# A change to a kernel

A Trainium2 kernel in Tile for eight cores. Each change is traced through the code before it is run; then its result is given, and at the end why.

## The inputs

From the reference program:

~~~python
kernel_name = 'mk_seq_preln_d2_jaxref_r8_324883'
~~~

The reference program's inputs, by name, type and shape, before any split over the cores:

~~~text
L0_attn_x: bfloat16 [2, 1024, 256]
L0_attn_W_attn: bfloat16 [256, 768]
L0_attn_W_proj: bfloat16 [256, 256]
L0_attn_lambda_q1: bfloat16 [256]
L0_attn_lambda_k1: bfloat16 [256]
L0_attn_lambda_q2: bfloat16 [256]
L0_attn_lambda_k2: bfloat16 [256]
L0_ffn_W_syn: bfloat16 [1024, 256]
L0_ffn_b_syn: bfloat16 [1024]
L0_ffn_W_out: bfloat16 [256, 1024]
L0_ffn_b_out: bfloat16 [256]
L0_ffn_gamma: bfloat16 [256]
L0_ffn_beta: bfloat16 [256]
L1_attn_Wq: bfloat16 [256, 2048]
L1_attn_Wk: bfloat16 [256, 2048]
L1_attn_Wv: bfloat16 [256, 2048]
L1_attn_Wo: bfloat16 [2048, 256]
L1_attn_bo: bfloat16 [256]
L1_ffn_w1: bfloat16 [256, 256]
L1_ffn_w3: bfloat16 [256, 256]
L1_ffn_w2: bfloat16 [256, 256]
L1_ffn_wr: bfloat16 [8, 256]
~~~

## The kernel

This version passes the check below. Parts that the changes do not touch are left out, as marked.

~~~python
import ml_dtypes
import numpy as np
import concourse.bass as bass
import concourse.tile as tile
from concourse import mybir
BF = mybir.dt.bfloat16
F32 = mybir.dt.float32
ALU = mybir.AluOpType
ACT = mybir.ActivationFunctionType
AX = mybir.AxisListType
LAM_INIT = 0.2
EPS = 1e-5
AIM = 93.5
GAIN3 = 0.6
ZAIM = 1.33
DENS = 1024 * 0.1647
GROUP = [list(range(8))]
def input_shard_spec():
    return {"L0_attn_x": ("core_a", None, None)}
def _consts():
    ident = np.eye(128, dtype=np.float32)
    sel = np.zeros((2, 2, 2, 128, 128), np.float32)
# ... lines 23 to 57 left out
def kernel(tc, ins, outs):
# ... lines 59 to 66 left out
    PE, V, S, G = nc.tensor, nc.vector, nc.scalar, nc.gpsimd
    pid_v = nc.vector.partition_id()
    b4_v = nc.vector.snap((pid_v // 4) * 4)
    with tc.sbuf_pool(name="sb", bufs=1) as sb, tc.sbuf_pool(name="wk", bufs=2) as wk, \
            tc.psum_pool(name="ps", bufs=2) as ps:
        def ps_s(dt=F32, w=1024):
            return ps.tile([128, w], dt, name="s", tag="s", bufs=2)
        def ps_t(dt=F32, w=512):
            return ps.tile([128, w], dt, name="t", tag="t", bufs=3)
        def ps_o(dt=F32, w=512):
            return ps.tile([128, w], dt, name="o", tag="o", bufs=1)
        def ps_m(dt=F32, w=512):
            return ps.tile([128, w], dt, name="m", tag="t", bufs=3)
        ET = mybir.EngineType
# ... lines 81 to 83 left out
        xb = sb.tile([128, 8, 256], BF, name="xb", tag="J4")
        idb = sb.tile([128, 128], BF, name="idb")
# ... lines 86 to 90 left out
        cb = sb.tile([128, bfc_np.shape[1]], BF, name="cb")
        fc = sb.tile([128, fc_np.shape[1]], F32, name="fc")
        lamv = sb.tile([128, 4, 2], BF, name="lamv")
# ... lines 94 to 98 left out
        wst = sb.tile([128, 2, 192], BF, name="wst")
        wa = ins["L0_attn_W_attn"].rearrange("(k p) n -> p k n", p=128)
        for k in range(2):
            nc.scalar.dma_start(out=wst[:, k, 0:128].rearrange("p (g c) -> p g c", g=4),
                                in_=wa[:, k, 0:512].rearrange("p (g c) -> p g c", g=4)[:, :, bass.ds(j_a * 32, 32)])
        nc.scalar.dma_start(out=wst[:, :, 128:192], in_=wa[:, :, bass.ds(j_a * 64 + 512, 64)])
        pid_s = nc.sync.partition_id()
        j_s = nc.sync.snap(pid_s % 4)
        nc.sync.dma_start(out=cb[:], in_=bfc_d[:])
        wsw = sb.tile([128, 4096], BF, name="wsw", tag="W8")
# ... lines 109 to 112 left out
        bm = sb.tile([128, 2], F32, name="bm")
        nc.sync.dma_start(out=bm[:], in_=bm_d[bass.ds(pid_s, 1)].rearrange("o p c -> (o p) c"))
        xo = sb.tile([128, 2, 256], BF, name="xo")
        nc.sync.dma_start(out=xo[:], in_=x[0, bass.ds(j_s * 256, 256), :].rearrange("(t p) e -> p t e", p=128))
        wpj = sb.tile([128, 2, 256], BF, name="wpj")
        nc.sync.dma_start(out=wpj[:], in_=ins["L0_attn_W_proj"].rearrange("(k p) n -> p k n", p=128))
        bs8 = sb.tile([128, 8], BF, name="bs8")
        nc.sync.dma_start(out=bs8[:], in_=ins["L0_ffn_b_syn"].rearrange("(p c) -> p c", c=8))
        bsr = sb.tile([64, 1024], BF, name="bsr")
# ... lines 122 to 124 left out
        w132 = sb.tile([128, 3, 2, 256], BF, name="w132")
        for i, n in enumerate(("w1", "w3", "w2")):
            nc.sync.dma_start(out=w132[:, i], in_=ins["L1_ffn_" + n].rearrange("(t p) d -> p t d", p=128))
        wr = sb.tile([8, 256], BF, name="wr")
        nc.sync.dma_start(out=wr[:], in_=ins["L1_ffn_wr"][:])
        vecs = sb.tile([128, 4, 256], BF, name="vecs")
        for i, n in enumerate(("L0_ffn_b_out", "L0_ffn_gamma", "L0_ffn_beta", "L1_attn_bo")):
            nc.sync.dma_start(out=vecs[:, i, :], in_=ins[n][:].partition_broadcast(128))
        wqkv = sb.tile([128, 3, 2, 2048], BF, name="wqkv")
        for i, n in enumerate(("Wk", "Wv", "Wq")):
            nc.sync.dma_start(out=wqkv[:, i], in_=ins["L1_attn_" + n].rearrange("(k p) n -> p k n", p=128))
        hsel = sb.tile([128, 1024], BF, name="hsel")
        nc.sync.dma_start(out=hsel[:], in_=hs_d[:])
        wo = sb.tile([128, 16, 256], BF, name="wo")
        nc.sync.dma_start(out=wo[:], in_=ins["L1_attn_Wo"].rearrange("(k p) n -> p k n", p=128))
        ident = idb[:]
        def sel(q, p, l):
            o = 128 * (1 + q * 4 + p * 2 + l)
            return cb[:, o:o + 128]
        identf = fc[:, 3:131]
        onesm = sb.tile([128, 128], BF, name="onesm")
        V.memset(onesm[:], 1.0 / 256)
        onesf = sb.tile([128, 128], F32, name="onesf")
        V.memset(onesf[:], 1.0)
        epst = sb.tile([128, 1], F32, name="epst")
        V.memset(epst[:], EPS)
        onesb5 = onesm[:].unsqueeze(1).to_broadcast([128, 4, 128])
        def busy(n):
            wp = ps_t()
            for i in range(n):
                PE.matmul(wp[:].rearrange("p (a b) -> p a b", a=4), onesm[:], onesb5, start=True, stop=True)
        busy(6)
        zt, qbz = [], []
        for i in range(2):
            z_ = sb.tile([128, 2, 2, 64], BF, name=f"ztile{i}")
            G.memset(z_[:], 0.0)
            zt.append(z_)
            b_ = sb.tile([128, 2, 128], BF, name=f"qbz{i}")
            qbz.append(b_)
        kvbd = [sb.tile([128, 8, 128], BF, name=f"kvbd{c}") for c in range(2)]
        ksb = sb.tile([128, 16, 2], BF, name="ksb")
        onesb = sb.tile([128, 1], BF, name="onesb")
        G.memset(onesb[:], 1.0)
        vaug = sb.tile([128, 8, 4, 17], BF, name="vaug")
        G.memset(vaug[:, :, :, 16:17], 1.0)
        xT = sb.tile([128, 2, 1024], BF, name="xT", tag="E4")
        st = sb.tile([128, 8, 6], F32, name="st")
        mv = sb.tile([128, 8, 2], F32, name="mv")
        r8 = sb.tile([128, 8], F32, name="r8")
        mps = ps_o()
        wc = sb.tile([128, 2, 192], F32, name="wc")
        whi = sb.tile([128, 2, 192], BF, name="whi")
        wlo = sb.tile([128, 2, 192], BF, name="wlo")
        tps = []
        for hf in range(2):
            tp = ps_t(BF, 1024)
            tps.append(tp)
            for t in range(4):
                for k in range(2):
                    PE.transpose(tp[:, (k * 4 + t) * 128:(k * 4 + t + 1) * 128],
                                 xb[:, 4 * hf + t, k * 128:(k + 1) * 128], ident)
        for k in range(2):
            PE.matmul(mps[:, 0:192], onesm[:], wst[:, k, :], start=k == 0, stop=k == 1)
        def stats(t):
            V.bn_stats(st[:, t, :], xb[:, t, :])
        def r_half(h):
            S.activation(r8[:, 4 * h:4 * h + 4], mv[:, 4 * h:4 * h + 4, 1], ACT.Ln, bias=epst[:])
            S.activation(r8[:, 4 * h:4 * h + 4], r8[:, 4 * h:4 * h + 4], ACT.Exp, scale=-0.5)
        def xT_half(h):
            S.copy(xT[:, :, h * 512:(h + 1) * 512], tps[h][:].rearrange("p (k q) -> p k q", k=2))
        lp = wk.tile([128, 2, 2], F32, name="lp")
        G.tensor_tensor(lp[:], lamv[:, 0:4:2, :], lamv[:, 1:4:2, :], ALU.mult)
        lr = wk.tile([128, 2], F32, name="lr")
        G.tensor_tensor(lr[:], lp[:, :, 0], lp[:, :, 1], ALU.add)
        lps = ps_t()
        PE.matmul(lps[:, 0:2], onesf[:], lr[:], start=True, stop=True)
        le = wk.tile([128, 2], F32, name="le")
        lam = wk.tile([128, 1], F32, name="lam")
        svec = sb.tile([128, 1], F32, name="svec")
        rbp = [ps_t() for h in range(2)]
        qk = [ps_s() for h in range(2)]
        def qk_mm(h):
            for n, (w, k) in enumerate(((whi, 0), (whi, 1), (wlo, 0), (wlo, 1))):
                PE.matmul(qk[h][:, 0:512], w[:, k, 0:128], xT[:, k, h * 512:(h + 1) * 512],
                          start=n == 0, stop=n == 3)
        def rb_mm(h):
            for t in range(4):
                PE.matmul(rbp[h][:, t * 128:(t + 1) * 128], r8[:, 4 * h + t:4 * h + t + 1].to_broadcast([128, 128]),
                          identf, start=True, stop=True)
# ... lines 214 to 219 left out
        S.activation(le[:], lps[:, 0:2], ACT.Exp)
        G.tensor_tensor(lam[:], le[:, 0:1], le[:, 1:2], ALU.subtract)
        G.tensor_scalar(lam[:], lam[:], LAM_INIT, None, ALU.add)
        G.tensor_tensor(svec[:], fc[:, 1:2], lam[:], ALU.mult)
        G.tensor_tensor(svec[:], svec[:], fc[:, 0:1], ALU.add)
        stats(4)
        for k in range(2):
            V.tensor_tensor(wc[:, k, :], wst[:, k, :], mps[:, 0:192], ALU.subtract)
        V.tensor_copy(whi[:], wc[:])
        stats(5)
        V.tensor_tensor(wlo[:], wc[:], whi[:], ALU.subtract)
        stats(6)
        stats(7)
# ... lines 233 to 236 left out
        rb = sb.tile([128, 1024], F32, name="rb", tag="B4")
        qkf = sb.tile([128, 1024], F32, name="qkf", tag="C4")
        qhi = sb.tile([128, 1024], BF, name="qhi", tag="Q2a")
        qlo = sb.tile([128, 1024], BF, name="qlo", tag="Q2b")
        def hs(h):
            return slice(h * 512, (h + 1) * 512)
        xT_half(1)
        S.activation(rb[:, hs(0)], rbp[0][:], ACT.Copy, scale=svec[:])
        V.tensor_tensor(qkf[:, hs(0)], qk[0][:, 0:512], rb[:, hs(0)], ALU.mult)
        r_half(1)
        S.copy(qhi[:, hs(0)], qkf[:, hs(0)])
        V.tensor_tensor(qlo[:, hs(0)], qkf[:, hs(0)], qhi[:, hs(0)], ALU.subtract)
        rb_mm(1)
        qk_mm(1)
        S.activation(rb[:, hs(1)], rbp[1][:], ACT.Copy, scale=svec[:])
        qa = [sb.tile([128, 1024], BF, name=f"qa{p}") for p in range(2)]
        ka = [sb.tile([128, 1024], BF, name=f"ka{p}") for p in range(2)]
        def expand(which, p, h, eng):
            dst = (qa, ka)[which][p]
            hs = slice(h * 512, (h + 1) * 512)
            e = ps_t()
            PE.matmul(e[:], sel(which, p, 0), qhi[:, hs], start=True, stop=False)
            PE.matmul(e[:], sel(which, p, 1), qlo[:, hs], start=False, stop=True)
            if eng is V:
                V.tensor_scalar(dst[:, hs], e[:], fc[:, 2:3] if which == 1 else 0.0, None, ALU.add)
            elif which == 1:
                S.activation(dst[:, hs], e[:], ACT.Identity, bias=fc[:, 2:3])
            else:
                S.copy(dst[:, hs], e[:])
        def v_proj():
            vps = ps_t()
            for t in range(8):
                for k in range(2):
                    PE.matmul(vps[:, t * 64:(t + 1) * 64], xT[:, k, t * 128:(t + 1) * 128], whi[:, k, 128:192],
                              start=k == 0, stop=k == 1)
            V.tensor_tensor(vaug[:, :, :, 0:16], vps[:].rearrange("p (t h d) -> p t h d", t=8, h=4),
                            r8[:].unsqueeze(2).unsqueeze(3).to_broadcast([128, 8, 4, 16]), ALU.mult)
        absum = sb.tile([128, 2], F32, name="absum")
        junk = sb.tile([128, 2048], BF, name="junk", tag="J4")
        sca = sb.tile([128, 2], F32, name="sca")
        thr = sb.tile([128, 2], F32, name="thr")
        nthr = sb.tile([128, 2], F32, name="nthr")
        tern = sb.tile([128, 4096], BF, name="tern", tag="T8")
        tsyn = tern[:, 0:2048]
        tout = tern[:, 2048:4096]
        ta = sb.tile([128, 2048], BF, name="ta", tag="D4")
        tb = sb.tile([128, 2048], BF, name="tb", tag="C4")
        def scales_a():
            S.activation(junk[:], wsw[:, 0:2048], ACT.Abs, accum_out=absum[:, 0:1])
            S.activation(junk[:], wsw[:, 2048:4096], ACT.Abs, accum_out=absum[:, 1:2])
        def scales_b():
            aps = ps_o()
            PE.matmul(aps[:, 0:2], onesf[:], absum[:], start=True, stop=True)
            asb = wk.tile([128, 2], F32, name="asb")
            S.copy(asb[:], aps[:, 0:2])
            G.tensor_scalar(sca[:], asb[:], 1.0 / (1024 * 256), None, ALU.mult)
            G.tensor_scalar(thr[:], sca[:], 1e-8, 0.5, ALU.add, ALU.mult)
            G.tensor_scalar(nthr[:], thr[:], -1.0, None, ALU.mult)
            G.tensor_scalar(rs1[:], sca[:, 0:1], 1e-30, None, ALU.max)
        def ternary(c, lo, hi, eng):
            sl = slice(c * 2048 + lo, c * 2048 + hi)
            eng.tensor_scalar(ta[:, lo:hi], wsw[:, sl], thr[:, c:c + 1], None, ALU.is_gt)
            eng.tensor_scalar(tb[:, lo:hi], wsw[:, sl], nthr[:, c:c + 1], None, ALU.is_lt)
            eng.tensor_tensor(tern[:, sl], ta[:, lo:hi], tb[:, lo:hi], ALU.subtract)
        tsT = sb.tile([128, 2, 1024], BF, name="tsT", tag="E4")
        toT = sb.tile([128, 8, 256], BF, name="toT")
        def tern_T(c, q, tp):
            for i in range(4 * q, 4 * q + 4):
                if c == 0:
                    k, t = i // 8, i % 8
                    src = tsyn[:, t * 256 + k * 128:t * 256 + (k + 1) * 128]
                else:
                    n, t = i // 2, i % 2
                    src = tout[:, t * 1024 + n * 128:t * 1024 + (n + 1) * 128]
                o = (i * 128) % tp.shape[1]
                PE.transpose(tp[:, o:o + 128], src, ident)
        fst = sb.tile([128, 3], F32, name="fst")
        jk8 = sb.tile([128, 8], F32, name="jk8")
        bsc = sb.tile([64, 1024], F32, name="bsc", tag="B4")
        bhl = sb.tile([64, 1024], BF, name="bhl")
        ones1 = sb.tile([64, 128], BF, name="ones1")
        rs1 = sb.tile([128, 1], F32, name="rs1")
        t0 = sb.tile([128, 1], F32, name="t0")
        sig = sb.tile([128, 1], F32, name="sig0")
        base0 = sb.tile([128, 1], F32, name="base0")
        astep = sb.tile([128, 2], F32, name="astep")
        dstep3 = sb.tile([128, 1], F32, name="dstep3")
        dstep = sb.tile([128, 1], F32, name="dstep")
        def stats_a():
            V.reciprocal(rs1[:], rs1[:])
            G.memset(ones1[:], 1.0)
            V.tensor_scalar(jk8[:], bs8[:], rs1[:], 0.0, ALU.mult, ALU.add, accum_out=fst[:, 1:2])
            V.scalar_tensor_tensor(jk8[:], jk8[:], 1.0, jk8[:], ALU.mult, ALU.mult, accum_out=fst[:, 2:3])
        def bias_ops():
            hv = (slice(0, 512), slice(512, 1024))
            for h in hv:
                yield lambda: G.tensor_scalar(bsc[:, h], bsr[:, h], rs1[0:64, :], None, ALU.mult)
            yield lambda: G.tensor_copy(bhl[:], bsc[:])
            for h in hv:
                yield lambda: G.tensor_tensor(bhl[32:33, h], bsc[32:33, h], bhl[32:33, h], ALU.subtract)
        def stats_b(sp):
            f3 = sb.tile([128, 3], F32, name="f3")
            V.tensor_scalar(f3[:], sp[:, 0:3], 1.0 / 1024, None, ALU.mult)
            nv = sb.tile([128, 1], F32, name="nv")
            V.scalar_tensor_tensor(nv[:], f3[:, 1:2], f3[:, 1:2], f3[:, 2:3], ALU.mult, ALU.subtract)
            V.tensor_tensor(nv[:], f3[:, 0:1], nv[:], ALU.subtract)
            V.tensor_scalar(nv[:], nv[:], 1e-20, None, ALU.max)
            S.activation(sig[:], nv[:], ACT.Ln)
            S.activation(sig[:], sig[:], ACT.Exp, scale=0.5)
            return f3
        def stats_c(f3):
            V.scalar_tensor_tensor(t0[:], sig[:], ZAIM, f3[:, 1:2], ALU.mult, ALU.add)
            V.scalar_tensor_tensor(base0[:], sig[:], ZAIM - AIM / DENS, f3[:, 1:2], ALU.mult, ALU.add)
            V.tensor_scalar(dstep[:], sig[:], 1.0 / DENS, None, ALU.mult)
            V.tensor_scalar(dstep3[:], sig[:], GAIN3 / DENS, None, ALU.mult)
            V.tensor_scalar(astep[:, 0:1], sig[:], AIM / DENS, None, ALU.mult)
            V.tensor_scalar(astep[:, 1:2], sig[:], GAIN3 * AIM / DENS, None, ALU.mult)
        send = sb.tile([128, 8, 128], BF, name="send")
        recv = sb.tile([128, 8, 128], BF, name="recv")
        mxs, ops, pts = {}, {}, {}
        def s_tile(n):
            u, p, h = n // 4, (n // 2) % 2, n % 2
            if u == 0:
                p, h = h, p
            if n % 4 == 0:
                mxs[u] = wk.tile([128, 2, 2, 2], F32, name="mx", tag="mx", bufs=3)
            tl = ps_s()
            for a in range(2):
                PE.matmul(tl[:, a * 512:(a + 1) * 512], qa[p][64 * a:64 * a + 64, u * 128:(u + 1) * 128],
                          ka[p][64 * a:64 * a + 64, h * 512:(h + 1) * 512], start=True, stop=True)
            V.tensor_reduce(mxs[u][:, p, :, h], tl[:].rearrange("p (a k) -> p a k", a=2), AX.X, ALU.max, negate=True)
        def z_ops(u, pp_=slice(0, 2)):
            z_ = zt[u % 2]
            mx = mxs[u]
            mm = wk.tile([128, 2, 2], F32, name="mm", tag="mm")
            V.tensor_tensor(mm[:, pp_], mx[:, pp_, :, 0], mx[:, pp_, :, 1], ALU.min)
            G.tensor_copy(z_[:, pp_, :, 32], mm[:, pp_])
            G.tensor_tensor(z_[:, pp_, :, 33], mm[:, pp_], z_[:, pp_, :, 32], ALU.subtract)
        def z_mm(u, ps_=(0, 1)):
            z_ = zt[u % 2]
            us = slice(u * 128, (u + 1) * 128)
            m = ps_m()
            for p in ps_:
                ms = slice(p * 128, (p + 1) * 128)
                PE.matmul(m[:, ms], sel(0, p, 0), qhi[:, us], start=True, stop=False)
                PE.matmul(m[:, ms], sel(0, p, 1), qlo[:, us], start=False, stop=False)
                PE.matmul(m[:, ms], z_[:, p].rearrange("p a c -> p (a c)"), ident, start=False, stop=True)
            n = len(ps_)
            S.copy(qbz[u % 2][:, ps_[0]:ps_[0] + n, :],
                   m[:, ps_[0] * 128:(ps_[0] + n) * 128].rearrange("p (b q) -> p b q", b=n))
        def st_pair(i):
            u, p, c = i // 8, (i // 4) % 2, (i // 2) % 2
            tl = [ps_t(), ps_t()]
            for kk in range(4):
                kt = 4 * c + kk
                for a in range(2):
                    r_ = slice(64 * a, 64 * a + 64)
                    PE.matmul(tl[a][:, kk * 128:(kk + 1) * 128], ka[p][r_, kt * 128:(kt + 1) * 128],
                              qbz[u % 2][r_, p, :], start=True, stop=True)
            for a in range(2):
                pt = wk.tile([128, 512], BF, name="pt", tag="pt", bufs=4)
                S.activation(pt[:], tl[a][:], ACT.Exp)
                pts[i + a] = pt
        def pv(i):
            u, p, c, a = i // 8, (i // 4) % 2, (i // 2) % 2, i % 2
            h = 2 * p + a
            if i % 8 == 0:
                ops[u] = ps_o()
            for kk in range(4):
                PE.matmul(ops[u][:, h * 17:(h + 1) * 17], pts[i][:, kk * 128:(kk + 1) * 128],
                          vaug[:, 4 * c + kk, h, :], start=(i % 8 == 0 and kk == 0),
                          stop=(i % 8 == 7 and kk == 3), skip_group_check=True)
        osbs = {}
        def finish_a(u):
            osbs[u] = wk.tile([128, 4, 17], F32, name="osb", tag="osb")
            S.copy(osbs[u][:].rearrange("p h d -> p (h d)"), ops[u][:, 0:68])
        def finish_b(u):
            osb = osbs[u]
            rcm = wk.tile([128, 2, 4], F32, name="rcm")
            rc = wk.tile([128, 4], F32, name="rc")
            V.reciprocal(rc[:], osb[:, :, 16])
            G.tensor_tensor(rcm[:], bm[:].unsqueeze(2).to_broadcast([128, 2, 4]),
                            rc[:].unsqueeze(1).to_broadcast([128, 2, 4]), ALU.mult)
            s, c = u // 2, (u % 2) * 64
            for b in range(2):
                G.tensor_tensor(send[:, 4 * b + s, c:c + 64].rearrange("p (h d) -> p h d", h=4), osb[:, :, 0:16],
                                rcm[:, b, :].unsqueeze(2).to_broadcast([128, 4, 16]), ALU.mult)
# ... lines 424 to 427 left out
        expand(1, 0, 0, V)
        V.tensor_tensor(qlo[:, hs(1)], qkf[:, hs(1)], qhi[:, hs(1)], ALU.subtract)
        expand(0, 1, 0, S)
        expand(1, 1, 0, S)
        bops = bias_ops()
        zp = None
        for n in range(32 + 7):
            if n < 32:
                s_tile(n)
                if n == 29:
                    z_ops(7, slice(0, 1))
                elif n == 31:
                    z_ops(7, slice(1, 2))
                elif n % 4 == 3:
                    z_ops(n // 4)
# ... lines 443 to 493 left out
        def bias_mm(t):
            for h in range(2):
                PE.matmul(zp[t][:, h * 512:(h + 1) * 512], ones1[:], bhl[:, h * 512:(h + 1) * 512],
                          start=True, stop=False, skip_group_check=True)
# ... lines 498 to 505 left out
        with tc.collective(replica_groups=GROUP, shared_outs=[recv[:]], sems=1) as cc:
            (rs,) = cc.sems
            inc = cc.remote_dma_broadcast_einops(recv[:], send[:], remote_sem=rs, rearrange="R P S F -> S P R F")
            cc.wait_inc(rs, inc, acquire=[recv[:]])
        G.memset(kvbd[0][:], 0.0)
        G.memset(kvbd[1][:], 0.0)
        def rstd(r, var):
            S.activation(r, var, ACT.Ln, bias=epst[:])
            S.activation(r, r, ACT.Exp, scale=-0.5)
        def transp(dst, src, eng=None):
            tp = ps_t(BF, 1024)
            for k in range(2):
                for t in range(2):
                    PE.transpose(tp[:, (k * 2 + t) * 128:(k * 2 + t + 1) * 128], src[:, t, k * 128:(k + 1) * 128],
                                 ident)
            (eng or V.tensor_copy)(dst[:].rearrange("p a b -> p (a b)"), tp[:, 0:512])
        attT = sb.tile([128, 2, 256], BF, name="attT")
        x1 = sb.tile([128, 2, 256], F32, name="x1")
        xf = sb.tile([128, 2, 256], F32, name="xf")
        xfb = sb.tile([128, 2, 256], BF, name="xfb")
        xfT = sb.tile([128, 2, 256], BF, name="xfT")
        s6 = sb.tile([128, 2, 6], F32, name="s6")
        m2 = sb.tile([128, 2, 2], F32, name="m2")
        r2 = sb.tile([128, 2], F32, name="r2")
# ... lines 530 to 532 left out
        att = sb.tile([128, 2, 256], BF, name="att")
        for t in range(2):
            V.tensor_tensor(att[:, t, :].rearrange("p (j c) -> p j c", j=4), recv[:, 0:4, t * 64:(t + 1) * 64],
                            recv[:, 4:8, t * 64:(t + 1) * 64], ALU.add)
            tp = ps_t(BF, 1024)
            for k in range(2):
                PE.transpose(tp[:, k * 128:(k + 1) * 128], att[:, t, k * 128:(k + 1) * 128], ident)
            (V.tensor_copy if t == 1 else S.copy)(attT[:, :, t * 128:(t + 1) * 128],
                                                  tp[:, 0:256].rearrange("p (k q) -> p k q", k=2))
        for t in range(2):
            pp = ps_t()
            for k in range(2):
                PE.matmul(pp[:, 0:256], attT[:, k, t * 128:(t + 1) * 128], wpj[:, k, :], start=k == 0, stop=k == 1)
            V.tensor_tensor(x1[:, t, :], pp[:, 0:256], xo[:, t, :], ALU.add)
            V.bn_stats(s6[:, t, :], x1[:, t, :])
            V.bn_aggr(m2[:, t, :], s6[:, t, :])
            rstd(r2[:, t:t + 1], m2[:, t, 1:2])
        busy(5)
        for t in range(2):
            V.tensor_scalar(xfb[:, t, :], x1[:, t, :], m2[:, t, 0:1], r2[:, t:t + 1], ALU.subtract, ALU.mult)
            tp = ps_t(BF, 1024)
            for k in range(2):
                PE.transpose(tp[:, k * 128:(k + 1) * 128], xfb[:, t, k * 128:(k + 1) * 128], ident)
            (V.tensor_copy if t == 1 else S.copy)(xfT[:, :, t * 128:(t + 1) * 128],
                                                  tp[:, 0:256].rearrange("p (k q) -> p k q", k=2))
        for t in range(2):
            G.tensor_scalar(xf[:, t, :], x1[:, t, :], m2[:, t, 0:1], r2[:, t:t + 1], ALU.subtract, ALU.mult)
        G.tensor_tensor(xf[:], xf[:], vecs[:, 0, :].unsqueeze(1).to_broadcast([128, 2, 256]), ALU.add)
        stats_c(f3)
        for t in range(2):
# ... lines 563 to 566 left out
        zs = sb.tile([128, 2, 1024], F32, name="zs", tag="Q8")
        jv = sb.tile([128, 1024], BF, name="jv", tag="Q2a")
        js = sb.tile([128, 1024], BF, name="js", tag="Q2b")
        zm = sb.tile([128, 2, 1024], F32, name="zm", tag="A8")
        cand = sb.tile([128, 2, 72], F32, name="cand")
        m17 = sb.tile([128, 2, 17], F32, name="m17")
        cn = sb.tile([128, 2, 4], F32, name="cn")
        tt = sb.tile([128, 2, 3], F32, name="tt")
        ntt = sb.tile([128, 2, 3], F32, name="ntt")
        dd = sb.tile([128, 2, 3], F32, name="dd")
        thz = sb.tile([128, 2], F32, name="thz")
        zb = sb.tile([128, 2, 1024], BF, name="zb", tag="D4")
        for t in range(2):
            S.copy(zb[:, t, :], zp[t][:])
        for t in range(2):
            S.copy(zs[:, t, :], zp[t][:])
        def count(t, n, thr_):
            V.tensor_scalar(jv[:], zb[:, t, :], thr_, None, ALU.is_ge, ALU.add, accum_out=cn[:, t, n:n + 1])
        def step(t, n):
            base = base0[:] if n == 0 else dd[:, t, n - 1:n]
            V.tensor_scalar(tt[:, t, n:n + 1], cn[:, t, n:n + 1], dstep3[:] if n == 2 else dstep[:], base,
                            ALU.mult, ALU.add)
            if n < 2:
                V.tensor_scalar(dd[:, t, n:n + 1], tt[:, t, n:n + 1], astep[:, n:n + 1], None, ALU.subtract)
        hid = sb.tile([128, 2, 1024], BF, name="hid", tag="B4")
        hT = sb.tile([128, 8, 256], BF, name="hT", tag="C4")
        def segmax(t, g):
            V.max(cand[:, t, g * 8:(g + 1) * 8], zm[:, t, g * 128:(g + 1) * 128])
        def mask(t):
            if t == 1:
                G.tensor_tensor(zm[:, t, :], js[:], zs[:, t, :], ALU.mult)
                return
            V.scalar_tensor_tensor(zm[:, t, :], zs[:, t, :], tt[:, t, 2:3], zs[:, t, :], ALU.is_lt, ALU.mult)
        def exact(t):
            S.activation(js[:], zp[t][:], ACT.Sign, bias=tt[:, t, 2:3], scale=-1.0, accum_out=cn[:, t, 3:4])
        def pick_ops(t):
            yield lambda: V.max(m17[:, t, 1:9], cand[:, t, 0:64])
            yield lambda: V.tensor_scalar(dd[:, t, 2:3], cn[:, t, 3:4], 0.5, 102.0 - 512.0, ALU.mult, ALU.add)
            yield lambda: V.match_replace(zm[:, t, 0:64], m17[:, t, 1:9], cand[:, t, 0:64], 0.0)
            yield lambda: V.max(m17[:, t, 9:17], zm[:, t, 0:64])
            yield lambda: V.scalar_tensor_tensor(cand[:, t, 0:17], fc[:, 131:148], dd[:, t, 2:3], m17[:, t, :],
                                                 ALU.is_equal, ALU.mult, accum_out=thz[:, t:t + 1])
            yield lambda: V.tensor_scalar(thz[:, t:t + 1], thz[:, t:t + 1], 0.0, None, ALU.max)
        yps = {}
        def hid_T(t):
            yps[t] = ps_o() if t == 0 else ps_m()
            for h in range(2):
                tp = ps_s(BF, 2048)
                for n in range(4):
                    c = (4 * h + n) * 128
                    PE.transpose(tp[:, n * 128:(n + 1) * 128], hid[:, t, c:c + 128], ident)
                S.copy(hT[:, 4 * h:4 * h + 4, t * 128:(t + 1) * 128],
                       tp[:, 0:512].rearrange("p (n q) -> p n q", n=4))
            for n in range(8):
                PE.matmul(yps[t][:, 0:256], hT[:, n, t * 128:(t + 1) * 128], toT[:, n, :], start=n == 0, stop=n == 7)
        def make_hid(t):
            V.scalar_tensor_tensor(hid[:, t, :], zs[:, t, :], thz[:, t:t + 1], zs[:, t, :], ALU.is_ge, ALU.mult)
        x2 = sb.tile([128, 2, 256], F32, name="x2")
        hb = sb.tile([128, 2, 256], BF, name="hb")
        sc2 = sb.tile([128, 1], F32, name="sc2")
        G.tensor_tensor(sc2[:], sca[:, 0:1], sca[:, 1:2], ALU.mult)
        G.tensor_tensor(x1[:], x1[:], vecs[:, 2, :].unsqueeze(1).to_broadcast([128, 2, 256]), ALU.add)
        ys = [wk.tile([128, 256], F32, name="y", tag="y") for t in range(2)]
        def ln_stats(t, src):
            V.bn_stats(s6[:, t, :], src)
            V.bn_aggr(m2[:, t, :], s6[:, t, :])
            rstd(r2[:, t:t + 1], m2[:, t, 1:2])
        def y_a(t):
            V.scalar_tensor_tensor(ys[t][:], yps[t][:, 0:256], sc2[:], xf[:, t, :], ALU.mult, ALU.add)
            ln_stats(t, ys[t][:])
            V.scalar_tensor_tensor(ys[t][:], ys[t][:], m2[:, t, 0:1], vecs[:, 1, :], ALU.subtract, ALU.mult)
        def y_b(t):
            V.scalar_tensor_tensor(x2[:, t, :], ys[t][:], r2[:, t:t + 1], x1[:, t, :], ALU.mult, ALU.add)
            ln_stats(t, x2[:, t, :])
        def y_c(t):
            V.tensor_scalar(hb[:, t, :], x2[:, t, :], m2[:, t, 0:1], r2[:, t:t + 1], ALU.subtract, ALU.mult)
        def cnt(t, n):
            count(t, n, t0[:] if n == 0 else tt[:, t, n - 1:n])
        cnt(0, 0)
        step(0, 0)
        cnt(0, 1)
        cnt(1, 0)
        step(0, 1)
        step(1, 0)
        cnt(0, 2)
        cnt(1, 1)
        step(0, 2)
        exact(0)
        step(1, 1)
        mask(0)
        cnt(1, 2)
        segmax(0, 0)
        step(1, 2)
        exact(1)
        mask(1)
        for g in range(1, 8):
            segmax(0, g)
        for t in range(2):
            V.tensor_copy(m17[:, t, 0:1], tt[:, t, 2:3])
        for op in pick_ops(0):
            op()
        make_hid(0)
        hid_T(0)
        for g in range(8):
            segmax(1, g)
        for op in pick_ops(1):
            op()
        make_hid(1)
        y_a(0)
        hid_T(1)
        y_b(0)
        y_c(0)
        busy(14)
        y_a(1)
        y_b(1)
        y_c(1)
        hbT = sb.tile([128, 2, 256], BF, name="hbT")
        transp(hbT, hb)
        man.__exit__(None, None, None)
        man = tc.manual_schedule(engines={ET.PE, ET.Activation, ET.DVE})
        man.__enter__()
        kn = sb.tile([128, 2, 2048], BF, name="kn", tag="T8")
        vn = sb.tile([128, 2, 2048], BF, name="vn", tag="W8")
        qT = sb.tile([128, 16, 256], BF, name="qT", tag="Q8")
        def evac(dst, src, eng, relu):
            if eng is V:
                (V.tensor_scalar(dst, src, 0.0, None, ALU.max) if relu else V.tensor_copy(dst, src))
            else:
                S.activation(dst, src, ACT.Relu if relu else ACT.Copy)
        def unit(mode, fill, dst, relu):
            if mode == "t":
                for h in range(2):
                    tl = ps_t()
                    fill(h, tl[:])
                    evac(dst[:, h * 512:(h + 1) * 512], tl[:], V if h == 0 else S, relu)
            else:
                tl = ps_s()
                for h in range(2):
                    fill(h, tl[:, h * 512:(h + 1) * 512])
                evac(dst, tl[:], V if mode == "V" else S, relu)
        def proj(i, t, c, mode):
            def fill(h, o):
                cs = c * 1024 + h * 512
                for k in range(2):
                    PE.matmul(o, hbT[:, k, t * 128:(t + 1) * 128], wqkv[:, i, k, cs:cs + 512],
                              start=k == 0, stop=k == 1)
            unit(mode, fill, (kn, vn)[i][:, t, c * 1024:(c + 1) * 1024], i == 0)
        def qproj(g, mode):
            def fill(h, o):
                for i in range(2):
                    f = g * 4 + 2 * h + i
                    for k in range(2):
                        PE.matmul(o[:, i * 256:(i + 1) * 256], wqkv[:, 2, k, f * 128:(f + 1) * 128], hbT[:, k, :],
                                  start=k == 0, stop=k == 1)
            unit(mode, fill, qT[:, g * 4:(g + 1) * 4, :].rearrange("p a b -> p (a b)"), True)
        kvs = sb.tile([128, 16, 64], BF, name="kvs")
        kva = [sb.tile([128, 8, 512], BF, name=f"kva{c}", tag=f"ex{c}") for c in range(2)]
        ksall = sb.tile([128, 8, 16], F32, name="ksall")
        def gather(dst, src):
            with tc.collective(replica_groups=GROUP, shared_outs=[dst], sems=1) as cc:
                (rs,) = cc.sems
                inc = cc.remote_dma_broadcast_einops(dst, src, remote_sem=rs, repeat="R p f -> S p R f")
                cc.wait_inc(rs, inc, acquire=[dst])
        def kv_half(c):
            for b in range(2):
                pp = ps_t()
                for i in range(4):
                    hp = c * 8 + 4 * b + i
                    for t in range(2):
                        PE.matmul(pp[:, i * 128:(i + 1) * 128], vn[:, t, hp * 128:(hp + 1) * 128],
                                  kn[:, t, hp * 128:(hp + 1) * 128], start=t == 0, stop=t == 1)
                pv_ = pp[:].rearrange("p (a b e) -> p a b e", a=4, b=2)
                hs_ = slice(c * 8 + 4 * b, c * 8 + 4 * b + 4)
                for r in range(2):
                    r_ = slice(64 * r, 64 * r + 64)
                    (V.tensor_copy if b == 0 else S.copy)(kvs[r_, hs_, :], pv_[r_, :, r, :])
            gather(kva[c][:], kvs[:, c * 8:c * 8 + 8, :].rearrange("p a e -> p (a e)"))
        proj(0, 0, 0, "V")
        proj(0, 1, 0, "S")
        proj(1, 0, 0, "t")
        proj(1, 1, 0, "V")
        proj(0, 0, 1, "S")
        proj(0, 1, 1, "t")
        kv_half(0)
        proj(1, 0, 1, "V")
        ksp = ps_o()
        for hp in range(16):
            for t in range(2):
                PE.matmul(ksp[:, hp:hp + 1], kn[:, t, hp * 128:(hp + 1) * 128], onesb[:, 0:1],
                          start=t == 0, stop=t == 1)
        kss = sb.tile([128, 16], F32, name="kss")
        V.tensor_copy(kss[:], ksp[:, 0:16])
        gather(ksall[:], kss[:])
        proj(1, 1, 1, "t")
        qproj(0, "S")
        kv_half(1)
        def kvsum(c):
            k01 = sb.tile([128, 2, 512], BF, name=f"k01{c}")
            V.tensor_tensor(k01[:], kva[c][:, bass.ds(b4_v, 2), :], kva[c][:, bass.ds(b4_v + 2, 2), :], ALU.add)
            k01v = k01[:].rearrange("p r (a e) -> p r a e", a=8)
            for hf in range(2):
                prt = slice(64 * hf, 64 * hf + 64)
                V.tensor_tensor(kvbd[c][prt, :, 64 * hf:64 * hf + 64], k01v[prt, 0], k01v[prt, 1], ALU.add)
        w132T = sb.tile([128, 3, 2, 256], BF, name="w132T")
        wrT = sb.tile([128, 2, 8], BF, name="wrT")
        def w_T(i):
            tp = ps_t(BF, 1024)
            for k in range(2):
                for t in range(2):
                    PE.transpose(tp[:, (k * 2 + t) * 128:(k * 2 + t + 1) * 128],
                                 w132[:, i, t, k * 128:(k + 1) * 128], ident)
            if i == 0:
                for k in range(2):
                    PE.transpose(tp[:, 512 + k * 8:512 + (k + 1) * 8], wr[:, k * 128:(k + 1) * 128], ident[0:8, 0:8])
                S.copy(wrT[:].rearrange("p a b -> p (a b)"), tp[:, 512:528])
            S.activation(w132T[:, i].rearrange("p a b -> p (a b)"), tp[:, 0:512], ACT.Copy,
                         scale=1.0 if i == 0 else 0.5)
        w2 = sb.tile([128, 16, 256], BF, name="w2", tag="T8")
        def w2_unit(g, mode):
            def fill(h, o):
                for i in range(2):
                    hp = g * 4 + 2 * h + i
                    PE.matmul(o[:, i * 256:(i + 1) * 256], kvbd[hp // 8][:, hp % 8, :], wo[:, hp, :], start=True, stop=True)
            unit(mode, fill, w2[:, g * 4:(g + 1) * 4, :].rearrange("p a b -> p (a b)"), False)
        qproj(1, "t")
        kvsum(0)
        qproj(2, "S")
        ksum = sb.tile([128, 16], F32, name="ksum")
        V.tensor_reduce(ksum[:], ksall[:, bass.ds(b4_v, 4), :].rearrange("p r a -> p a r"), AX.X, ALU.add)
        for hf in range(2):
            V.tensor_copy(ksb[64 * hf:64 * hf + 64, :, hf], ksum[64 * hf:64 * hf + 64, :])
        qproj(3, "t")
        w2_unit(0, "S")
        dn = ps_o()
        for hp in range(16):
            for t in range(2):
                PE.matmul(dn[:, t * 32 + 2 * hp:t * 32 + 2 * hp + 2], qT[:, hp, t * 128:(t + 1) * 128], ksb[:, hp, :],
                          start=True, stop=True)
        w2_unit(1, "S")
        rd = sb.tile([128, 2, 32], F32, name="rd")
        rdb = sb.tile([128, 2, 4, 32], BF, name="rdb")
        V.tensor_scalar(rd[:].rearrange("p t h -> p (t h)"), dn[:, 0:64], 1e-6, None, ALU.max)
        V.reciprocal(rd[:], rd[:])
        rd2 = rd[:].unsqueeze(2).to_broadcast([128, 2, 2, 32])
        V.tensor_copy(rdb[:, :, 0::2, :], rd2)
        V.tensor_tensor(rdb[:, :, 1::2, :], rd2, rdb[:, :, 0::2, :], ALU.subtract)
        busy(2)
        rtp = ps_t(BF, 1024)
        for t in range(2):
            PE.transpose(rtp[:, t * 128:(t + 1) * 128], rdb[:, t].rearrange("p a h -> p (a h)"), ident)
        rdT = sb.tile([128, 256], BF, name="rdT")
        S.copy(rdT[:], rtp[:, 0:256])
        kvsum(1)
        w_T(0)
        qn = sb.tile([128, 16, 256], BF, name="qn", tag="W8")
        bcs = sb.tile([128, 4, 512], BF, name="bcs", tag="A8")
        wops = [ps_o(), None]
        def norm(t, g):
            tl = [ps_t(), ps_s(w=512)]
            ts_ = slice(t * 128, (t + 1) * 128)
            for i in range(4):
                for a in range(2):
                    r_ = slice(64 * a, 64 * a + 64)
                    j = g * 4 + i
                    PE.matmul(tl[a][:, i * 128:(i + 1) * 128], hsel[r_, j * 128:(j + 1) * 128],
                              rdT[r_, ts_], start=True, stop=True)
            v_ = [tl[a][:].rearrange("p (i q) -> p i q", i=4) for a in range(2)]
            b_ = bcs[:, 2 * t + g, :].rearrange("p (i q) -> p i q", i=4)
            S.copy(b_, v_[1])
            V.tensor_tensor(qn[:, g * 4:g * 4 + 4, ts_], v_[0], qT[:, g * 4:g * 4 + 4, ts_], ALU.mult)
            V.tensor_tensor(qn[:, 8 + g * 4:12 + g * 4, ts_], b_, qT[:, 8 + g * 4:12 + g * 4, ts_], ALU.mult)
        norm(0, 0)
        w_T(1)
        w2_unit(2, "V")
        norm(0, 1)
        w_T(2)
        w2_unit(3, "S")
        wops[1] = ps_m()
        def y_mm(t, g):
            for n in list(range(g * 4, g * 4 + 4)) + list(range(8 + g * 4, 12 + g * 4)):
                PE.matmul(wops[t][:, 0:256], qn[:, n, t * 128:(t + 1) * 128], w2[:, n, :],
                          start=n == 0, stop=n == 15)
        norm(1, 0)
        y_mm(0, 0)
        norm(1, 1)
        tnh = sb.tile([128, 1], F32, name="tnh")
        S.activation(tnh[:], epst[:], ACT.Tanh)
        y_mm(0, 1)
        y_mm(1, 0)
        y_mm(1, 1)
        x3 = sb.tile([128, 2, 256], F32, name="x3")
        x3b = sb.tile([128, 2, 256], BF, name="x3b")
        h3 = sb.tile([128, 2, 256], BF, name="h3")
        h3T = sb.tile([128, 2, 256], BF, name="h3T")
        h1T = sb.tile([128, 2, 256], BF, name="h1T")
        h2 = sb.tile([128, 2, 256], BF, name="h2")
        gt = sb.tile([128, 2, 8], BF, name="gt")
        G.tensor_tensor(x2[:], x2[:], vecs[:, 3, :].unsqueeze(1).to_broadcast([128, 2, 256]), ALU.add)
        ve = sb.tile([128, 2], F32, name="ve")
        mhalf = sb.tile([128, 1], F32, name="mhalf")
        G.memset(mhalf[:], -0.5)
        def x3_a(t):
            V.tensor_tensor(x3[:, t, :], wops[t][:, 0:256], x2[:, t, :], ALU.add)
            V.bn_stats(s6[:, t, :], x3[:, t, :])
            V.bn_aggr(m2[:, t, :], s6[:, t, :])
            V.tensor_scalar(ve[:, t:t + 1], m2[:, t, 1:2], EPS, None, ALU.add)
            G.tensor_tensor(r2[:, t:t + 1], ve[:, t:t + 1], mhalf[:], ALU.pow)
        def x3_b(t):
            V.tensor_scalar(h3[:, t, :], x3[:, t, :], m2[:, t, 0:1], r2[:, t:t + 1], ALU.subtract, ALU.mult)
            tp = ps_t(BF, 1024)
            for k in range(2):
                PE.transpose(tp[:, k * 128:(k + 1) * 128], h3[:, t, k * 128:(k + 1) * 128], ident)
            S.copy(h3T[:, :, t * 128:(t + 1) * 128], tp[:, 0:256].rearrange("p (k q) -> p k q", k=2))
        def silu_a(src):
            e = wk.tile([128, 256], F32, name="sig", tag="sig")
            S.activation(e[:], src, ACT.Tanh, scale=0.5)
            return e
        def silu_b(dst, e, src):
            if len(dst.shape) == 3:
                V.scalar_tensor_tensor(dst, e[:].rearrange("p (a b) -> p a b", a=2), 1.0,
                                       src.rearrange("p (a b) -> p a b", a=2), ALU.add, ALU.mult)
            else:
                V.scalar_tensor_tensor(dst, e[:], 1.0, src, ALU.add, ALU.mult)
        def ffn_a(t):
            ts_ = slice(t * 128, (t + 1) * 128)
            pp = ps_s()
            for i in range(2):
                for k in range(2):
                    PE.matmul(pp[:, i * 128:(i + 1) * 128], w132T[:, 0, k, i * 128:(i + 1) * 128], h3T[:, k, ts_],
                              start=k == 0, stop=k == 1)
            for k in range(2):
                PE.matmul(pp[:, 512:520], h3T[:, k, ts_], wrT[:, k, :], start=k == 0, stop=k == 1)
            return pp, silu_a(pp[:, 0:256])
        def ffn_a2(t, pe):
            silu_b(h1T[:, :, t * 128:(t + 1) * 128], pe[1], pe[0][:, 0:256])
        ges = {}
        def route_a(t, pp):
            lg = pp[:, 512:520]
            m8 = wk.tile([128, 8], F32, name="m8")
            V.max(m8[:], lg)
            nm = wk.tile([128, 1], F32, name="nm")
            V.tensor_scalar(nm[:], m8[:, 0:1], -1.0, None, ALU.mult)
            ges[t] = wk.tile([128, 8], F32, name="ge"), m8
            S.activation(ges[t][0][:], lg, ACT.Exp, bias=nm[:])
        def route_b(t, pp):
            ge, m8 = ges[t]
            gs = wk.tile([128, 1], F32, name="gs")
            V.scalar_tensor_tensor(ge[:], pp[:, 512:520], m8[:, 1:2], ge[:], ALU.is_ge, ALU.mult, accum_out=gs[:])
            V.reciprocal(gs[:], gs[:])
            V.tensor_scalar(gt[:, t, :], ge[:], gs[:], None, ALU.mult)
        def ffn_b(t):
            pp = ps_t()
            for k in range(2):
                PE.matmul(pp[:, 0:256], h1T[:, k, t * 128:(t + 1) * 128], w132T[:, 1, k, :], start=k == 0, stop=k == 1)
            silu_b(h2[:, t, :], silu_a(pp[:, 0:256]), pp[:, 0:256])
        x3_a(0)
# ... lines 923 to 928 left out
        xall = sb.tile([128, 8, 512], BF, name="xall", tag="ex0")
        gather(xall[:], x3b[:].rearrange("p a b -> p (a b)"))
        ffn_a2(0, f0)
        route_a(0, f0[0])
# ... lines 933 to 944 left out
        ysb = sb.tile([128, 16], F32, name="ysb")
# ... lines 946 to 952 left out
        yall = sb.tile([128, 8, 16], F32, name="yall")
        gather(yall[:], ysb[:])
        ytb = sb.tile([128, 16], BF, name="ytb")
        with nc.allow_low_precision("rounded once, after the sum"):
            V.tensor_reduce(ytb[:], yall[:].rearrange("p r f -> p f r"), AX.X, ALU.add)
        fp = ps_t()
        for k in range(2):
            PE.matmul(fp[0:8, 0:256], ytb[:, k * 8:(k + 1) * 8], w132T[:, 2, k, :], start=k == 0, stop=k == 1)
        fo = sb.tile([8, 256], BF, name="fo")
        V.tensor_tensor(fo[:], fp[0:8, 0:256], x3[0:8, 0, :], ALU.add)
        nc.sync.dma_start(out=of[0:8, :], in_=fo[:])
        man.__exit__(None, None, None)
~~~

## The check

Each version is built for the chip and then run in the instruction-level simulator with its race detector on. The run must end, and the outputs must be finite and agree with the reference within bounds. A version can fail by a data race, a semaphore race, a deadlock, NaN or inf, wrong values, a read of memory that it has not written, or a refusal by the build. The simulator fills memory that was never written with NaN and refuses most reads of bytes that still belong to an earlier tile. Tile gives a tile its slot at its first write; tiles of one tag take their slots in the order in which the code first writes them, while other ready work may be reordered; a deadlock over slots is found when the kernel is built.

## Change 1, to the kernel above

~~~diff
--- before.py
+++ after.py
@@ -719,9 +719,9 @@
                         PE.matmul(o[:, i * 256:(i + 1) * 256], wqkv[:, 2, k, f * 128:(f + 1) * 128], hbT[:, k, :],
                                   start=k == 0, stop=k == 1)
             unit(mode, fill, qT[:, g * 4:(g + 1) * 4, :].rearrange("p a b -> p (a b)"), True)
-        kvs = sb.tile([128, 16, 64], BF, name="kvs")
-        kva = [sb.tile([128, 8, 512], BF, name=f"kva{c}", tag=f"ex{c}") for c in range(2)]
-        ksall = sb.tile([128, 8, 16], F32, name="ksall")
+        kvs = [sb.tile([128, 512 + 32 * (1 - c)], BF, name=f"kvs{c}") for c in range(2)]
+        kva = [sb.tile([128, 8, 512 + 32 * (1 - c)], BF, name=f"kva{c}", tag=f"ex{c}") for c in range(2)]
+        ksall = kva[0][:, :, 512:544].bitcast(F32)
         def gather(dst, src):
             with tc.collective(replica_groups=GROUP, shared_outs=[dst], sems=1) as cc:
                 (rs,) = cc.sems
@@ -736,11 +736,10 @@
                         PE.matmul(pp[:, i * 128:(i + 1) * 128], vn[:, t, hp * 128:(hp + 1) * 128],
                                   kn[:, t, hp * 128:(hp + 1) * 128], start=t == 0, stop=t == 1)
                 pv_ = pp[:].rearrange("p (a b e) -> p a b e", a=4, b=2)
-                hs_ = slice(c * 8 + 4 * b, c * 8 + 4 * b + 4)
+                kv_ = kvs[c][:, 256 * b:256 * b + 256].rearrange("p (a e) -> p a e", a=4)
                 for r in range(2):
                     r_ = slice(64 * r, 64 * r + 64)
-                    (V.tensor_copy if b == 0 else S.copy)(kvs[r_, hs_, :], pv_[r_, :, r, :])
-            gather(kva[c][:], kvs[:, c * 8:c * 8 + 8, :].rearrange("p a e -> p (a e)"))
+                    (V.tensor_copy if b == 0 else S.copy)(kv_[r_], pv_[r_, :, r, :])
         proj(0, 0, 0, "V")
         proj(0, 1, 0, "S")
         proj(1, 0, 0, "t")
@@ -748,25 +747,27 @@
         proj(0, 0, 1, "S")
         proj(0, 1, 1, "t")
         kv_half(0)
-        proj(1, 0, 1, "V")
         ksp = ps_o()
         for hp in range(16):
             for t in range(2):
                 PE.matmul(ksp[:, hp:hp + 1], kn[:, t, hp * 128:(hp + 1) * 128], onesb[:, 0:1],
                           start=t == 0, stop=t == 1)
-        kss = sb.tile([128, 16], F32, name="kss")
-        V.tensor_copy(kss[:], ksp[:, 0:16])
-        gather(ksall[:], kss[:])
+        V.tensor_copy(kvs[0][:, 512:544].bitcast(F32), ksp[:, 0:16])
+        gather(kva[0][:], kvs[0][:])
+        proj(1, 0, 1, "V")
         proj(1, 1, 1, "t")
         qproj(0, "S")
         kv_half(1)
+        gather(kva[1][:], kvs[1][:])
         def kvsum(c):
             k01 = sb.tile([128, 2, 512], BF, name=f"k01{c}")
-            V.tensor_tensor(k01[:], kva[c][:, bass.ds(b4_v, 2), :], kva[c][:, bass.ds(b4_v + 2, 2), :], ALU.add)
+            yield lambda: V.tensor_tensor(k01[:], kva[c][:, bass.ds(b4_v, 2), 0:512],
+                                          kva[c][:, bass.ds(b4_v + 2, 2), 0:512], ALU.add)
             k01v = k01[:].rearrange("p r (a e) -> p r a e", a=8)
             for hf in range(2):
                 prt = slice(64 * hf, 64 * hf + 64)
-                V.tensor_tensor(kvbd[c][prt, :, 64 * hf:64 * hf + 64], k01v[prt, 0], k01v[prt, 1], ALU.add)
+                yield lambda: V.tensor_tensor(kvbd[c][prt, :, 64 * hf:64 * hf + 64], k01v[prt, 0], k01v[prt, 1],
+                                              ALU.add)
         w132T = sb.tile([128, 3, 2, 256], BF, name="w132T")
         wrT = sb.tile([128, 2, 8], BF, name="wrT")
         def w_T(i):
@@ -788,9 +789,10 @@
                     hp = g * 4 + 2 * h + i
                     PE.matmul(o[:, i * 256:(i + 1) * 256], kvbd[hp // 8][:, hp % 8, :], wo[:, hp, :], start=True, stop=True)
             unit(mode, fill, w2[:, g * 4:(g + 1) * 4, :].rearrange("p a b -> p (a b)"), False)
-        qproj(1, "t")
-        kvsum(0)
-        qproj(2, "S")
+        for op in kvsum(0):
+            op()
+        qproj(1, "S")
+        qproj(2, "V")
         ksum = sb.tile([128, 16], F32, name="ksum")
         V.tensor_reduce(ksum[:], ksall[:, bass.ds(b4_v, 4), :].rearrange("p r a -> p a r"), AX.X, ALU.add)
         for hf in range(2):
@@ -806,9 +808,13 @@
         rd = sb.tile([128, 2, 32], F32, name="rd")
         rdb = sb.tile([128, 2, 4, 32], BF, name="rdb")
         V.tensor_scalar(rd[:].rearrange("p t h -> p (t h)"), dn[:, 0:64], 1e-6, None, ALU.max)
+        ks1 = kvsum(1)
+        next(ks1)()
         V.reciprocal(rd[:], rd[:])
+        next(ks1)()
         rd2 = rd[:].unsqueeze(2).to_broadcast([128, 2, 2, 32])
         V.tensor_copy(rdb[:, :, 0::2, :], rd2)
+        next(ks1)()
         V.tensor_tensor(rdb[:, :, 1::2, :], rd2, rdb[:, :, 0::2, :], ALU.subtract)
         busy(2)
         rtp = ps_t(BF, 1024)
@@ -816,7 +822,6 @@
             PE.transpose(rtp[:, t * 128:(t + 1) * 128], rdb[:, t].rearrange("p a h -> p (a h)"), ident)
         rdT = sb.tile([128, 256], BF, name="rdT")
         S.copy(rdT[:], rtp[:, 0:256])
-        kvsum(1)
         w_T(0)
         qn = sb.tile([128, 16, 256], BF, name="qn", tag="W8")
         bcs = sb.tile([128, 4, 512], BF, name="bcs", tag="A8")
@@ -834,7 +839,7 @@
             b_ = bcs[:, 2 * t + g, :].rearrange("p (i q) -> p i q", i=4)
             S.copy(b_, v_[1])
             V.tensor_tensor(qn[:, g * 4:g * 4 + 4, ts_], v_[0], qT[:, g * 4:g * 4 + 4, ts_], ALU.mult)
-            V.tensor_tensor(qn[:, 8 + g * 4:12 + g * 4, ts_], b_, qT[:, 8 + g * 4:12 + g * 4, ts_], ALU.mult)
+            (G if g else V).tensor_tensor(qn[:, 8 + g * 4:12 + g * 4, ts_], b_, qT[:, 8 + g * 4:12 + g * 4, ts_], ALU.mult)
         norm(0, 0)
         w_T(1)
         w2_unit(2, "V")
~~~

### Trace

1. The hunks in order.
- Tiles: `kvs` becomes two tiles, [128, 544] and [128, 512] bf16. `kva[0]` becomes [128, 8, 544] under tag `ex0`. `ksall` becomes an fp32 view of columns 512:544 of `kva[0]`.
- `kv_half`: it writes `kv_`, a view of `kvs[c]`, and its `gather` moves out.
- Order: the `ksp` matmuls now precede `proj(1, 0, 1, "V")`. The copy goes to `kvs[0][:, 512:544].bitcast(F32)`. There are two gathers where there were three, and `kss` is gone.
- `kvsum` becomes a generator of lambdas that read columns 0:512.
- `kvsum(0)` runs before `qproj(1)`. `qproj(1)` moves from tag `t` to tag `s` with mode "S", and `qproj(2)` takes mode "V".
- `kvsum(1)` is interleaved with the `rd` operations, and its old place is emptied.
- `norm`: for g = 1 the second product runs on `G`.

2. Do the shapes of `kvs` and `kva` match? For c = 0, 512 + 32·1 = 544. For c = 1, 512. `gather(kva[0][:], kvs[0][:])` has source [128, 544] and destination [128, 8, 544] under "R p f -> S p R f". The second pair is [128, 512] and [128, 8, 512]. Both agree.

3. Does each head pair land in the right column? For c = 0, b = 0, i = 0, hp = 0 and the columns are 0:64. For b = 0, i = 3, hp = 3 and the columns are 192:256. For c = 1, b = 1, i = 3, hp = 15 and the columns are 256 + 192 = 448 to 512. The old layout put hp at (hp % 8)·64 of its half, and 7·64 = 448. `kv_[r_]` is [64, 4, 64], as is `pv_[r_, :, r, :]`. The reader `k01[:].rearrange("p r (a e) -> p r a e", a=8)` uses the same order, so the placement holds.

4. Is every byte of `kvs[0]` written before its gather? Columns 0:256 come from b = 0 on V, 256:512 from b = 1 on S, each for both partition halves. Columns 512:544 come from `V.tensor_copy(kvs[0][:, 512:544].bitcast(F32), ksp[:, 0:16])`, that is 16 fp32 in 64 bytes. The gather is written after that copy, so all 1088 bytes per partition have writers. `kvs[1]` has its 512 columns from `kv_half(1)`, which precedes its gather.

5. Is the fp32 view legal? The offset is 512·2 = 1024 bytes, a multiple of 4, relative to the tile. The rank pitch in `kva[0]` is 1088 bytes, 272 fp32 words, also whole. The Trainium skill (SBUF page) asks that an operand start at a multiple of its element size, which this satisfies if the tile starts aligned. The view is [128, 8, 16], and `bass.ds(b4_v, 4)` reaches ranks 0..3 or 4..7. It stays inside.

6. Does moving fp32 bits through a bf16 transfer harm them? Both ends are bf16, so no cast is asked for and the bytes are copied. A low half-word may look like a bf16 NaN, but `ksall` reads the two halves back as one fp32, and the sums `kva[c][..., 0:512]` never touch those columns. No compute instruction reads the half-words as bf16. What a check on the transfer itself would make of them is not shown; this stays as a residual doubt.

7. Are the `ksp` matmuls early for `kn`? They read all 16 head pairs of both t. `proj(0, 0, 0)`, `proj(0, 1, 0)`, `proj(0, 0, 1)` and `proj(0, 1, 1)` write all of `kn`, and all four stand above `kv_half(0)`. For each column, t = 0 starts and t = 1 stops before the next column starts, so no open group in that bank is cut.

8. Are the inputs of `kv_half(1)` ready? It reads `vn` for hp 8..15, written by `proj(1, 0, 1)` and `proj(1, 1, 1)`. Both remain above it.

9. Do the lambdas bind the wrong `prt`? In `for op in kvsum(0): op()` each lambda runs while the generator is paused at its own yield. On the first trip the sum fills `k01`. On the second, prt = 0:64. On the third, prt = 64:128. `next(ks1)()` behaves likewise, and three `next` calls consume the three yields. The late binding closes there.

10. Can `kvsum(0)` block the gather it waits for? DVE order is: V copies of `kv_half(0)`, the `ksp` copy, evacuations, V copies of `kv_half(1)`, then `kvsum(0)`. Everything feeding either gather is ahead of the wait. ACT's copies for both halves depend only on earlier PE work. No return edge exists, and the eight cores run the same order.

11. PSUM slots, tag `s`, two slots: `qproj(0)`, `qproj(1)`, `qproj(2)`, then `w2_unit(0)`, `w2_unit(1)`. `qproj(2)` needs `qproj(0)`'s slot, whose ACT evacuation precedes the `kv_half(1)` copies. `w2_unit(0)` needs `qproj(1)` evacuated by ACT, and `w2_unit(1)` needs `qproj(2)` evacuated by V ahead of the `ksum` reduction. Tag `o`: `ksp`, then `dn`, then `wops[0]`, each read before the next. None waits on a later instruction.

12. `ksb` for `dn`: `ksum` reads `ksall` after the gather of `kva[0]`, whose `acquire=[dst]` covers the whole tile including columns 512:544. The two copies into `ksb` precede `dn`. The wait that went with the old `ksall` gather is replaced by this one.

13. `kvsum(1)` after `rd`: its first operation waits for `kva[1]`, whose sources precede `kvsum(0)` on V. The PE work of `dn` uses no `kvbd`, and `w2_unit(0)` and `w2_unit(1)` use `kvbd[0]` only (hp 0..7). `w2_unit(2)` and `w2_unit(3)` use `kvbd[1]`, now finished earlier. The order remains acyclic.

14. Tag `ex0`: `xall` follows `kva[0]`. The readers of `kva[0]` now include the `ksum` reduction, and `ksall` is a view of the same tile, so the release covers it. The reduction precedes `xall` by far in the code, and `shared_outs=[dst]` names the buffer that remote cores write. This reuse closes.

15. Is the new GPSIMD product legal? Its operands are `b_` in `bcs`, `qT` and `qn`, all SBUF; the PSUM operands `v_[0]` and `v_[1]` stay with V and S. The Trainium skill (GPSIMD page) forbids only PSUM there. For t = 0, g = 1, it writes `qn[:, 12:16, 0:128]`, disjoint from V's 4:8. `b_` comes from `S.copy` across engines and `y_mm` reads across engines, both seen by dependency tracking. The slot `W8` is first written by V in `norm(0, 0)`, so G does not open it.

16. Space: `ex0` gains 512 bytes and `ksall` gives up 512. `kvs` goes from 2048 to 2112 and `kss` gives up 64. The total does not grow apart from padding.

17. Weighing: no step ends in a fault. The riskiest new access is the fp32 tail carried in `kva[0]`. It is closed by the copy into `kvs[0][:, 512:544]` standing ahead of `gather(kva[0][:], kvs[0][:])` and by `acquire=[dst]`. The doubt left is how bf16-typed transfers of fp32 bits are checked. The forecast is a pass.

Verdict before the run: it passes the check (chance of passing: 80 in 100).

### Result

The version produced NaN or inf.

~~~text
concourse.bass_interp.WorkerFailure: Worker process crashed during simulation: 4 (exit code 1)
Worker 4 raised bass_rust.NonfiniteError: kvs0_1718 has 8 nan elements, 0.011488970588235293%
~~~

## Trying a fix

Worker 4 reports 8 NaN elements in kvs0_1718, 0.01149% of them. 8 over that share is 69632 = 128·544, so the whole of kvs[0] was counted as bf16, not the 2048 fp32 values of its tail. The change's V.tensor_copy(kvs[0][:, 512:544].bitcast(F32), ksp[:, 0:16]) stores fp32 sums there, and gather(kva[0][:], kvs[0][:]) sends them as bf16. A low half-word has arbitrary bits; with exponent 255 and a nonzero fraction it reads as NaN. Step 6 left this as a doubt. The joint gather needs a tail that is finite bf16: each sum as a rounded value plus its remainder, in the same 32 columns. That keeps one bf16 payload and its readers. No other printed line bitcasts into a gather.

~~~diff
--- before.py
+++ after.py
@@ -722,5 +722,5 @@
         kvs = [sb.tile([128, 512 + 32 * (1 - c)], BF, name=f"kvs{c}") for c in range(2)]
         kva = [sb.tile([128, 8, 512 + 32 * (1 - c)], BF, name=f"kva{c}", tag=f"ex{c}") for c in range(2)]
-        ksall = kva[0][:, :, 512:544].bitcast(F32)
+        ksall = kva[0][:, :, 512:544]
         def gather(dst, src):
             with tc.collective(replica_groups=GROUP, shared_outs=[dst], sems=1) as cc:
@@ -753,5 +753,6 @@
                 PE.matmul(ksp[:, hp:hp + 1], kn[:, t, hp * 128:(hp + 1) * 128], onesb[:, 0:1],
                           start=t == 0, stop=t == 1)
-        V.tensor_copy(kvs[0][:, 512:544].bitcast(F32), ksp[:, 0:16])
+        V.tensor_copy(kvs[0][:, 512:528], ksp[:, 0:16])
+        V.tensor_tensor(kvs[0][:, 528:544], ksp[:, 0:16], kvs[0][:, 512:528], ALU.subtract)
         gather(kva[0][:], kvs[0][:])
         proj(1, 0, 1, "V")
@@ -794,8 +795,9 @@
         qproj(1, "S")
         qproj(2, "V")
-        ksum = sb.tile([128, 16], F32, name="ksum")
+        ksum = sb.tile([128, 32], F32, name="ksum")
         V.tensor_reduce(ksum[:], ksall[:, bass.ds(b4_v, 4), :].rearrange("p r a -> p a r"), AX.X, ALU.add)
         for hf in range(2):
-            V.tensor_copy(ksb[64 * hf:64 * hf + 64, :, hf], ksum[64 * hf:64 * hf + 64, :])
+            V.tensor_tensor(ksb[64 * hf:64 * hf + 64, :, hf], ksum[64 * hf:64 * hf + 64, 0:16],
+                            ksum[64 * hf:64 * hf + 64, 16:32], ALU.add)
         qproj(3, "t")
         w2_unit(0, "S")
~~~

Every element of kvs[0] is now a true bf16 number, and all 544 columns are written before the gather. The rank sum gives 32 fp32 columns whose halves are added into ksb. The pair keeps about 16 bits of each sum, ample before ksb rounds to bf16. ksum grows by 64 bytes per partition. A fault further on, in the new order or in G's product, may have been hidden by the early stop; that is the main risk. Chance of passing: 85 in 100.

The patched version passed the check.

The run confirms that finite bf16 pairs in columns 512:544 pass; the patched version was not run on a chip. The patch removes the non-finite bf16 elements that the check reported and keeps the joint gather. It gives up exact fp32 sums and adds one subtraction. "and its readers" is false: the `ksb` copies became additions. Nor is a finite bf16 tail the only way: F32 tiles with bf16 views for the other columns could serve, untested.

## Why change 1 failed

The deciding rule is the simulator's finiteness check, known from the message: it judges the elements as bf16, whatever view the receiver later takes. The whole-tile count points to the gather as the likely trigger; the message does not name the operation. With evenly spread bits, one half-word in 256 has all exponent bits set, so 2,048 low halves give about eight non-finite ones.

Before the change, `kss` went to `ksall` with F32 on both ends, so no half-word was typed bf16.

The Trainium skill (DMA page) describes the default operation as a memory copy and a cast as needing differing dtypes, so the bits should arrive intact. By that account the objection comes from the simulator's check, and the fp32 values read back on a chip should be unharmed (not run).

The trace in hindsight. Step 6 reached the place and let it go, leaving the check on the transfer as a "residual doubt".

It weighed only what compute instructions read, and gave no ground for expecting the transfer to go unchecked. The stated check fails on NaN or inf in the run, and `kvs[0][:]` is itself a bf16 operand of the gather. The count was never made; on spread bits it makes a non-finite half-word close to certain on a core.

Step 17 named the same access as the riskiest but closed it with the write order and `acquire=[dst]`. Those settle who writes the bytes and when, not which values they form under the declared dtype. The patched version leaves that order as it was and changes only the values carried and how they are summed. The 1,088-byte pitch and the space sums of step 16 hold.

To carry over. When a change packs fp32 bits into a bf16 tile that a collective then sends as bf16, count the half-words whose exponent bits can all be ones: this simulator's check judges the sent tile as bf16, even if the receiver casts the bits back.
